# A change to a kernel

A Trainium2 kernel in raw Bass. Each change is traced through the code before it is run; then its result is given, and at the end why.

## The inputs

The reference program's inputs, by name, type and shape:

~~~text
x: float32 [4, 1024, 256]
ctx_1024: float32 [4, 77, 256]
mask_BxS2_bk0: bool [4, 77]
L0_attn_Wq: float32 [128, 256]
L0_attn_bq: float32 [128]
L0_attn_Wk: float32 [128, 256]
L0_attn_bk: float32 [128]
L0_attn_Wv: float32 [128, 256]
L0_attn_bv: float32 [128]
L0_attn_Wo: float32 [256, 128]
L0_attn_bo: float32 [256]
L0_xattn_w_q: float32 [256, 256]
L0_xattn_b_q: float32 [256]
L0_xattn_w_kv: float32 [256, 512]
L0_xattn_b_kv: float32 [512]
L0_xattn_w_out: float32 [256, 256]
L0_xattn_b_out: float32 [256]
L0_ffn_ln_g: float32 [256]
L0_ffn_ln_b: float32 [256]
L0_ffn_w1: float32 [1024, 256]
L0_ffn_w2: float32 [256, 1024]
L1_attn_Wq: float32 [256, 256]
L1_attn_bq: float32 [256]
L1_attn_Wk: float32 [256, 256]
L1_attn_bk: float32 [256]
L1_attn_Wv: float32 [256, 256]
L1_attn_bv: float32 [256]
L1_attn_Wo: float32 [256, 256]
L1_attn_bo: float32 [256]
L1_attn_conv_w: float32 [16, 16, 3]
L1_attn_conv_b: float32 [16]
L1_xattn_ln_x_g: float32 [256]
L1_xattn_ln_x_b: float32 [256]
L1_xattn_ln_l_g: float32 [256]
L1_xattn_ln_l_b: float32 [256]
L1_xattn_q_gamma: float32 [64]
L1_xattn_k_gamma: float32 [64]
L1_xattn_W_q: float32 [256, 256]
L1_xattn_W_kv: float32 [256, 512]
L1_xattn_W_out: float32 [256, 256]
L1_xattn_b_out: float32 [256]
L1_ffn_gate_w: float32 [8, 256]
L1_ffn_w_gate: float32 [8, 256, 352]
L1_ffn_w_up: float32 [8, 256, 352]
L1_ffn_w_down: float32 [8, 352, 256]
L1_ffn_sw_gate: float32 [256, 704]
L1_ffn_sw_up: float32 [256, 704]
L1_ffn_sw_down: float32 [704, 256]
~~~

## The kernel

This version passes the check below. Parts that the changes do not touch are left out, as marked.

~~~python
import math
from contextlib import ExitStack
import concourse.bass as bass
from concourse import mybir
F32 = mybir.dt.float32
F32R = mybir.dt.float32r
BF16 = mybir.dt.bfloat16
F16 = mybir.dt.float16
I32 = mybir.dt.int32
U32 = mybir.dt.uint32
ALU = mybir.AluOpType
ACT = mybir.ActivationFunctionType
AXIS = mybir.AxisListType
P = 128
B = 4
S = 1024
# ... lines 17 to 19 left out
NT = B * TB
# ... lines 21 to 27 left out
        self.sem = sem
        self.base = PRIME
    def at(self, n):
        return self.base + n
# ... lines 32 to 1564 left out
def stage_conv_attention(core, w):
# ... lines 1566 to 1616 left out
    with ExitStack() as ctx:
# ... lines 1618 to 1626 left out
        K = [sb(f"K{i}", [P, DC, S + 2], F32) for i in range(2)]
# ... lines 1628 to 1654 left out
        def turned_mix(b, tile):
            return K[b % 2][:, :, 1 + tile * P:1 + (tile + 1) * P]
# ... lines 1657 to 1663 left out
        with nc.Block() as block:
# ... lines 1665 to 1693 left out
            def _(g):
                for i in range(2):
                    g.memset(K[i][:, :, 0:1], 0.0).then_inc(cleared.sem, 1)
                    g.memset(K[i][:, :, S + 1:S + 2], 0.0).then_inc(cleared.sem, 1)
                g.memset(zeros, 0.0).then_inc(zeros_built.sem, 1)
                def add_taps(hh):
                    b, h = hh // H, hh % H
                    for ch in range(DC):
# ... lines 1702 to 1705 left out
                        g.tensor_scalar(KC[:, ch, :], K[b % 2][:, ch, 1:S + 1], taps[:, ch, 3 * h + 1:3 * h + 2], 1.0,
# ... lines 1707 to 1736 left out
            def _(t):
# ... lines 1738 to 1829 left out
                for u in range(ALL + TAIL):
# ... lines 1831 to 1833 left out
                    if u >= MIX_LAG + 4 and (u - MIX_LAG - 4) % 4 == 0 and (u - MIX_LAG - 4) // 4 < GROUPS * B:
                        if b and at in (5, 9):
                            t.wait_ge(mixT_ready.sem, mixT_ready.at(4 * (b - 1) + (at - 1) // 2))
                        elif b and at in (13, 17):
                            t.wait_ge(added.sem, added.at(4 * (b - 1) + (at - 9) // 2))
                        elif b + 1 < B and at - 1 in NORM_FILL:
                            t.wait_ge(n.xT_ready.sem, n.xT_ready.at(4 * (b + 1) + NORM_FILL[at - 1] + 1))
                        elif b + 1 < B and at - 1 in Q_FILL:
                            t.wait_ge(q_whole.sem, q_whole.at(4 * (b + 1) + Q_FILL[at - 1] + 1))
                        elif b + 1 < B and at - 1 in K_FILL:
                            t.wait_ge(k_ready.sem, k_ready.at(4 * (b + 1) + K_FILL[at - 1] + 1))
                        elif b + 1 < B and at - 1 in V_FILL:
# ... lines 1846 to 1868 left out
            def _(a):
                def tap(hh, ch, k):
# ... lines 1871 to 1877 left out
                    a.activation(tap_of[:, ch, :], K[b % 2][:, ch, k:S + k], ACT.Copy,
# ... lines 1879 to 1906 left out
                def move_keys(b, k, bank):
# ... lines 1908 to 1911 left out
                    a.activation(K[b % 2][:, m, 1 + half * HALF:1 + (half + 1) * HALF], bank,
                                 ACT.Identity, bias=bk[:, m:m + 1]).then_inc(k_ready.sem, 1)
                def move_turned(b, k):
                    a.wait_ge(mix_turned.sem, mix_turned.at(4 * b + k + 1))
                    a.activation(K[b % 2][:, :, 1 + 2 * k * P:1 + (2 * k + 2) * P],
# ... lines 1917 to 1974 left out
            def _(v):
# ... lines 1976 to 2059 left out
                for ch in range(DC):
                    v.tensor_scalar(KC[:, ch, :], K[0][:, ch, 1:S + 1], taps[:, ch, 1:2], None, ALU.mult)\
                        .then_inc(first_taps.sem, 1)
                for ch in range(DC):
                    v.wait_ge(first_taps.sem, first_taps.at(ch + 1))
                    v.scalar_tensor_tensor(KC[:, ch, :], K[0][:, ch, 0:S], taps[:, ch, 0:1], KC[:, ch, :], ALU.mult,
                                           ALU.add).then_inc(first_taps.sem, 1)
                for ch in range(DC):
                    v.wait_ge(first_taps.sem, first_taps.at(DC + ch + 1))
                    v.scalar_tensor_tensor(KC[:, ch, :], K[0][:, ch, 2:S + 2], taps[:, ch, 2:3], KC[:, ch, :], ALU.mult,
# ... lines 2070 to 2134 left out
def stage_latent_attention(core, w):
# ... lines 2136 to 2178 left out
    with ExitStack() as ctx:
# ... lines 2180 to 2370 left out
        with nc.Block() as block:
# ... lines 2372 to 2382 left out
            def _(t):
# ... lines 2384 to 2470 left out
                for b in range(B):
                    for s in range(STEPS):
# ... lines 2473 to 2479 left out
                        elif s < TB + 4:
# ... lines 2481 to 2682 left out
                    v.bn_stats(n.stats[:, tile, :], X[:, TB * b + tile, :]).then_inc(n.stats_done.sem, 1)
                def aggregate(b, tile):
                    v.wait_ge(n.normed.sem, n.normed.at(TB * b))
                    v.wait_ge(n.stats_done.sem, n.stats_done.at(TB * b + tile + 1))
                    v.bn_aggr(n.mv[:, tile, :], n.stats[:, tile, :]).then_inc(n.mv_done.sem, 1)
                def apply(b, tile):
                    v.wait_ge(n.turned.sem, n.turned.at(4 * b))
                    v.wait_ge(n.rstd_ready.sem, n.rstd_ready.at(b + 1))
                    v.tensor_scalar(n.xn[:, tile, :], X[:, TB * b + tile, :], n.mv[:, tile, 0:1],
                                    n.rstd[:, tile:tile + 1], ALU.subtract, ALU.mult).then_inc(n.normed.sem, 1)
                def behind(b, u):
                    if u >= 2 and u % 2 == 0 and (u - 2) // 2 < PAIRS:
                        invert(PAIRS * b + (u - 2) // 2)
                    if u >= 7 and u % 2 and (u - 7) // 2 < PAIRS:
                        add(PAIRS * b + (u - 7) // 2)
                for b in range(B):
                    for s in range(STEPS):
                        if b:
                            behind(b - 1, U + s)
                        if 0 <= s - 2 < TB:
                            normalize_qk(b, s - 2)
                        if TB <= s < TB + 4:
                            value_left(b, 2 * (s - TB))
                            value_left(b, 2 * (s - TB) + 1)
                        if 0 <= s - 3 < TB:
                            qk_low(b, s - 3)
                        if s < TB:
                            add_squares(b, s)
                    for u in range(U):
                        maximum(b, u)
                        behind(b, u)
                        if b + 1 < B and 8 <= u < 12:
                            stats(b + 1, 2 * u - 16)
                            stats(b + 1, 2 * u - 15)
                        if b + 1 < B and 11 <= u < 15:
                            aggregate(b + 1, 2 * u - 22)
                            aggregate(b + 1, 2 * u - 21)
                        if b + 1 < B and 22 <= u < 22 + TB:
                            apply(b + 1, u - 22)
                for s in range(STEPS):
                    behind(B - 1, U + s)
    n.done(B, True)
    cleared.passed(6)
    qk_ready.passed(2 * TILES)
    for k in (qk_summed, raw_ready, squared, sizes, floored, inverse, unit_ready, qk_turned, q_high, k_high, v_summed,
              v_high, v_left, v_middle, v_low, biased):
        k.passed(TILES)
    for k in (scored, masked, own_max, max_ready, probs_ready, probs_high, probs_low, added):
        k.passed(ALL)
    for k in turned:
        k.passed(16 * ALL // 4)
    for k in (mixed, inverted, mixT_ready, projected):
        k.passed(PAIRS * B)
def stage_expert_ffn(core, w, out):
    nc, PS, X = core.nc, core.PS, core.X
    c = core.count
    E, F = 8, 352
    FK = [P, P, F - 2 * P]
    SHARED = E
    ROUTED = 2 * NT + E - 1
    A0, R0, B0 = 0, NT, NT + ROUTED
    K = B0 + NT
    GU = DC * F
# ... lines 2746 to 2752 stand in the diff
    weight_high = c("f_weight_high")
    weight_low = c("f_weight_low")
    weight_low_late = c("f_weight_low_late")
    saved = [c(f"f_saved{b}") for b in range(B)]
    stats_done, mv_done = c("f_stats_done"), c("f_mv_done")
    eps_added, rstd_ready = c("f_eps_added"), c("f_rstd_ready")
    normed = c("f_normed")
    g_turned, xT_ready = c("f_turned"), c("f_xT_ready")
    gated = c("f_gated")
    route = c("f_route_steps")
    route_exp = c("f_route_exp")
    ranked = c("f_ranked")
    spread = c("f_spread", False)
    rows_cleared = c("expert_rows_cleared")
    x_turned, x_high, x_low = c("f_x_turned"), c("f_x_high"), c("f_x_low")
    upped, silu_ready, product = c("f_upped"), c("f_silu"), c("f_product")
    h_turned, h_high, h_low = c("f_h_turned"), c("f_h_high"), c("f_h_low")
    downed = c("f_downed")
    a_added, y_kept, b_added, b_steps = c("f_a_added"), c("f_y_kept"), c("f_b_added"), c("f_b_steps")
    a_in, a_out = [c(f"f_a_in{i}") for i in range(3)], [c(f"f_a_out{i}") for i in range(3)]
    x_in, y_out = [c(f"f_x_in{i}") for i in range(3)], [c(f"f_y_out{i}") for i in range(2)]
    x_first = [c(f"f_x_first{i}", False) for i in range(3)]
    b_in, b_out = [c(f"f_b_in{i}") for i in range(3)], [c(f"f_b_out{i}") for i in range(3)]
    g_in = [c(f"f_g_in{i}", False) for i in range(4)]
    kept = nc.dram_tensor("f_kept_rows", (NT * P, D), F32, kind="Internal").ap()
    xs, ys = core.expert_rows, nc.dram_tensor("f_expert_out", (ROUTED * P, D), F32, kind="Internal").ap()
    result = out.rearrange("b s d -> (b s) d")
    def rows(dram, t):
        return dram[t * P:(t + 1) * P, :]
    with ExitStack() as ctx:
        base = (nc.sbuf_base + 31) // 32 * 32
        arena = nc.sbuf_top - base
        ctx.enter_context(nc.sbuf_tensor("f_arena", [P, arena // 4], F32))
        at = base
        def place(name, shape, dt=F32, where=None):
            nonlocal at
            size = 1
            for s in shape[1:]:
                size *= s
            size = (size * (2 if dt == BF16 else 4) + 31) // 32 * 32
            if where is None:
                where, at = at, at + size
                assert at <= base + arena
            return nc.alloc_sbuf_tensor_at("f_" + name, shape, dt, offset=where)
        high_at = at
        WH = place("weights_high", [P, E + 1, NW], F32R)
        low_at = at
        WL = place("weights_low", [P, E + 1, NW], F32R)
        raw = [place(f"weights_raw{i}", [P, NW], F32, low_at + 4 * NW * i) for i in range(E + 1)]
        xTH = [place(f"xT_high{i}", [P, DC, P], F32R) for i in range(2)]
        xTL = [place(f"xT_low{i}", [P, DC, P], F32R) for i in range(2)]
        silu = place("silu", [P, F])
        prod = [place(f"prod{i}", [P, F]) for i in range(2)]
        hTH, hTL = place("hT_high", [P, 3, P], F32R), place("hT_low", [P, 3, P], F32R)
        tile_at = [at + 4 * D * i for i in range(7)]
        T = [place(f"tile{i}", [P, D]) for i in range(7)]
        share = place("share", [P, 2, NT])
        slots = place("slots", [P, 2, NT], I32)
        te = place("tile_expert", [P, ROUTED], I32)
        tmp_at = high_at + ON_POOL * NW * 4
        def tmp(name, shape, dt=F32):
            nonlocal tmp_at
            size = 1
# ... lines 2816 to 2829 left out
        before_f, before = tmp("before_f", [P, P]), tmp("before", [P, P], BF16)
# ... lines 2831 to 2854 left out
        def split_high(a, n):
            gate(core, a, weight_in[n], weight_in[n].at(16))
            a.activation(WH[:, split_order[n], :], raw[split_order[n]][:], ACT.Copy).then_inc(weight_high.sem, 1)
        def split_low(eng, n, lo, hi, done):
            eng.wait_ge(weight_high.sem, weight_high.at(n + 1))
            eng.tensor_tensor(WL[:, split_order[n], lo:hi], raw[split_order[n]][:, lo:hi],
                              WH[:, split_order[n], lo:hi].bitcast(F32), ALU.subtract).then_inc(done.sem, 1)
        k = 0
        def step(v, ins):
            nonlocal k
            ins.then_inc(route.sem, 1)
            k += 1
            v.wait_ge(route.sem, route.at(k))
        def per_tile(ap):
            return ap.unsqueeze(2).to_broadcast([P, NT, E])
        def per_expert(ap):
            return ap.unsqueeze(1).to_broadcast([P, NT, E])
        logits = PS[:, 7 * BANK:7 * BANK + NT * E].rearrange("p (t e) -> p t e", e=E)
        rank = PS[:, 7 * BANK:7 * BANK + (NT + 1) * E].rearrange("p (t e) -> p t e", e=E)
        def pick_first(v):
            step(v, v.tensor_reduce(top[0][:], logits, AXIS.X, ALU.max))
            step(v, v.tensor_tensor(shifted[:], logits, per_tile(top[0][:]), ALU.subtract))
            step(v, v.scalar_tensor_tensor(cell[:], shifted[:], 0.0, per_expert(number[:]), ALU.is_equal, ALU.mult))
            step(v, v.tensor_reduce(top_at[0][:], cell[:], AXIS.X, ALU.min))
            step(v, v.tensor_tensor(pick[0][:], per_expert(number[:]), per_tile(top_at[0][:]), ALU.is_equal))
            step(v, v.scalar_tensor_tensor(masked[:], pick[0][:], NEG, shifted[:], ALU.mult, ALU.add))
        def pick_second(v):
            step(v, v.tensor_reduce(top[1][:], masked[:], AXIS.X, ALU.max))
            step(v, v.tensor_tensor(lowered[:], masked[:], per_tile(top[1][:]), ALU.subtract))
            step(v, v.scalar_tensor_tensor(cell[:], lowered[:], 0.0, per_expert(number[:]), ALU.is_equal, ALU.mult))
            step(v, v.tensor_reduce(top_at[1][:], cell[:], AXIS.X, ALU.min))
            step(v, v.tensor_tensor(pick[1][:], per_expert(number[:]), per_tile(top_at[1][:]), ALU.is_equal))
            step(v, v.tensor_tensor(chosen[:, 0:NT, :], pick[0][:], pick[1][:], ALU.add))
        HE = E // 2
        end = ends[1][:, HE:HE + E]
        def place_experts(v):
            v.wait_ge(ranked.sem, ranked.at(1))
            step(v, v.tensor_tensor(over[:], rank[:, NT, :].unsqueeze(2).to_broadcast([P, E, NT]),
                                    tile_rows[:].unsqueeze(1).to_broadcast([P, E, NT]), ALU.is_gt))
            step(v, v.tensor_reduce(tiles[:], over[:], AXIS.X, ALU.add))
            step(v, v.tensor_copy(ends[0][:, HE:HE + E], tiles[:]))
            for i in range(3):
                shift, old, new = 1 << i, ends[i % 2], ends[(i + 1) % 2]
                step(v, v.tensor_tensor(new[:, HE:HE + E], old[:, HE:HE + E], old[:, HE - shift:HE - shift + E],
                                        ALU.add))
            step(v, v.tensor_tensor(first_tile[:], end, tiles[:], ALU.subtract))
            step(v, v.tensor_scalar(first_row[:], first_tile[:], float(P), None, ALU.mult))
        def place_rows(v):
            step(v, v.tensor_tensor(where[:], rank[:, 0:NT, :], per_expert(first_row[:]), ALU.add))
            for i in range(2):
                step(v, v.tensor_tensor(cell[:], pick[i][:], where[:], ALU.mult))
                step(v, v.tensor_reduce(slot_f[i][:], cell[:], AXIS.X, ALU.add))
                step(v, v.tensor_copy(slots[:, i, :], slot_f[i][:]))
        def place_tiles(v):
            step(v, v.tensor_tensor(passed[:], tile_number[:].unsqueeze(2).to_broadcast([P, ROUTED, E]),
                                    end.unsqueeze(1).to_broadcast([P, ROUTED, E]), ALU.is_ge))
            step(v, v.tensor_reduce(te_f[:], passed[:], AXIS.X, ALU.add))
            step(v, v.tensor_scalar(te[:], te_f[:], float(E - 1), None, ALU.min))
        def weigh_picks(v):
            v.wait_ge(route_exp.sem, route_exp.at(2))
            step(v, v.tensor_reduce(total[:], scores[:], AXIS.X, ALU.add))
            step(v, v.reciprocal(inv[:], total[:]))
            step(v, v.tensor_tensor(second[:], second_exp[:], inv[:], ALU.mult))
            step(v, v.tensor_tensor(pair_sum[:], inv[:], second[:], ALU.add))
            step(v, v.tensor_scalar(pair_eps[:], pair_sum[:], 1e-20, None, ALU.add))
# ... lines 2920 to 2927 stand in the diff
        high_plan = {i: i + 1 for i in range(ON_POOL)}
        high_plan[16], high_plan[18], high_plan[R0 + 20] = ON_POOL + 1, ON_POOL + 2, E + 1
        def g_bank(k):
            return PS[:, (k % 2) * BANK:(k % 2) * BANK + F]
        def u_bank(k):
            return PS[:, (2 + k % 2) * BANK:(2 + k % 2) * BANK + F]
        xT_bank = PS[:, 4 * BANK:4 * BANK + D]
        hT_bank = PS[:, 5 * BANK:5 * BANK + 3 * P]
        def gate_bank(b, ch):
            return (2 * ch + b % 2) * BANK
        def y_bank(k):
            bank = 6 + (k % 2 if k > R0 else 0)
            return PS[:, bank * BANK:bank * BANK + D]
        def is_routed(k):
            return R0 <= k < B0
        def y_free(eng, k):
            if k >= B0:
                eng.wait_ge(b_added.sem, b_added.at(k - B0 + 1))
            elif k >= R0:
                eng.wait_ge(y_kept.sem, y_kept.at(k - R0 + 1))
            elif k >= 0:
                eng.wait_ge(a_added.sem, a_added.at(k + 1))
        gathered = [T[6], T[2], T[0], T[1]]
        with nc.Block() as block:
            @block.sync
            def _(sp):
                def save(b):
                    sp.dma_start(kept[b * S:(b + 1) * S, :].rearrange("(t p) d -> p t d", p=P),
                                 X[:, TB * b:TB * (b + 1), :]).then_inc(saved[b].sem, 16)
                save(0)
                sp.dma_start(gate_w[:], chunked(w["gate_w"])).then_inc(gate_in.sem, 16)
                load_net(sp, 0)
                for b in range(1, B):
                    save(b)
                for n in range(1, E + 1):
                    load_net(sp, n)
                for s in range(K + 3):
                    k = s - 3
                    if 0 <= k < R0:
                        sp.wait_ge(a_added.sem, a_added.at(k + 1))
                        sp.dma_start(rows(kept, k), T[k % 3][:]).then_inc(a_out[k % 3].sem, 16)
                    if is_routed(k):
                        r = k - R0
                        sp.wait_ge(y_kept.sem, y_kept.at(r + 1))
                        sp.dma_start(rows(ys, r), T[r % 2][:]).then_inc(y_out[r % 2].sem, 16)
                    if B0 <= k < K:
                        t = k - B0
                        sp.wait_ge(b_added.sem, b_added.at(t + 1))
                        sp.dma_start(rows(result, t), T[3 + t % 3][:]).then_inc(b_out[t % 3].sem, 16)
                    if s < R0:
                        if s % TB == 0:
                            sp.wait_ge(saved[s // TB].sem, saved[s // TB].at(16))
                        if s >= 3:
                            sp.wait_ge(a_out[s % 3].sem, a_out[s % 3].at(16 * (s // 3)))
                        sp.dma_start(T[s % 3][:], rows(kept, s)).then_inc(a_in[s % 3].sem, 16)
                    if is_routed(s + 3) and s >= R0:
                        r = s + 3 - R0
                        sp.wait_ge(x_turned.sem, x_turned.at(s + 1))
                        sp.dma_start(T[3 + r % 3][:], rows(xs, r)).then_inc(x_in[r % 3].sem, 16)
                    if B0 <= s < K:
                        t = s - B0
                        if t >= 3:
                            sp.wait_ge(b_out[t % 3].sem, b_out[t % 3].at(16 * (t // 3)))
                        else:
                            sp.wait_ge(x_turned.sem, x_turned.at(B0))
                        sp.dma_start(T[3 + t % 3][:], rows(kept, t)).then_inc(b_in[t % 3].sem, 16)
                    if s == R0 + 4:
                        sp.wait_ge(downed.sem, downed.at(R0))
                        load_net(sp, E + 1)
                for i in range(3):
                    sp.wait_ge(b_out[i].sem, b_out[i].at(16 * len(range(i, NT, 3))))
            @block.gpsimd
            def _(g):
                def unit_norms(b):
                    here = slice(TB * b, TB * (b + 1))
                    gate(core, g, mv_done, mv_done.at(TB * b + TB))
                    g.tensor_scalar(var_eps[:, here], mv[:, here, 1:2].rearrange("p t a -> p (t a)"), 1e-5, 1.0,
                                    ALU.add, ALU.mult).then_inc(eps_added.sem, 1)
                    g.wait_ge(eps_added.sem, eps_added.at(b + 1))
                    g.tensor_tensor(rstd[:, here], var_eps[:, here], core.minus_half[:, 0:TB], ALU.pow)\
                        .then_inc(rstd_ready.sem, 1)
                unit_norms(0)
                unit_norms(1)
                split_low(g, 0, 0, NW, weight_low)
                unit_norms(2)
                unit_norms(3)
                g.memset(before_f[:], 1.0).then_inc(const_built.sem, 1)
                g.memset(every[:], 1.0).then_inc(const_built.sem, 1)
                g.memset(chosen[:, NT, :], 0.0).then_inc(const_built.sem, 1)
                for i in range(2):
                    g.memset(ends[i][:, 0:E // 2], 0.0).then_inc(const_built.sem, 1)
                g.iota(number[:], pattern=[[1, E]], base=-E, channel_multiplier=0,
                       allow_small_or_imprecise_dtypes=True).then_inc(const_built.sem, 1)
                g.iota(tile_rows[:], pattern=[[P, NT]], base=0, channel_multiplier=0,
                       allow_small_or_imprecise_dtypes=True).then_inc(const_built.sem, 1)
                g.iota(tile_number[:], pattern=[[1, ROUTED]], base=0, channel_multiplier=0,
                       allow_small_or_imprecise_dtypes=True).then_inc(const_built.sem, 1)
                g.wait_ge(const_built.sem, const_built.at(8))
                g.affine_select(out=before_f[:], in_=before_f[:], compare_op=ALU.is_gt, fill=0.0,
                                base=0, pattern=[[1, P]], channel_multiplier=-1).then_inc(const_built.sem, 1)
                g.wait_ge(const_built.sem, const_built.at(9))
                g.tensor_copy(before[:], before_f[:]).then_inc(const_built.sem, 1)
                for n in range(1, ON_POOL + 1):
                    split_low(g, n, 0, NW, weight_low)
                g.wait_ge(rows_cleared.sem, rows_cleared.at(16 * 8))
                g.wait_ge(route.sem, route.at(PLACED))
                for t in range(NT):
                    for i in range(2):
                        g.indirect_dma_start(xs[:, :], bass.IndirectOffsetOnAxis(ap=slots[:, i, t:t + 1], axis=0),
                                             X[:, t, :], None).then_inc(spread.sem, 16)
                g.wait_ge(spread.sem, spread.at(16 * 2 * NT))
                for r in range(3):
                    g.dma_start(T[3 + r][:], rows(xs, r)).then_inc(x_first[r].sem, 16)
                split_low(g, E + 1, 0, NW, weight_low)
                for i in range(2):
                    g.wait_ge(y_out[i].sem, y_out[i].at(16 * len(range(i, ROUTED, 2))))
                for t in range(NT):
                    g.wait_ge(b_added.sem, b_added.at(t - 1))
                    for i in range(2):
                        j = (2 * t + i) % 4
                        g.indirect_dma_start(gathered[j][:], None, ys[:, :],
                                             bass.IndirectOffsetOnAxis(ap=slots[:, i, t:t + 1], axis=0))\
                            .then_inc(g_in[j].sem, 16)
            @block.tensor
            def _(t):
                expert = {}
                def turn_half(b, u):
                    if u == 0:
                        t.wait_ge(product.sem, product.at(b - 1))
                    t.wait_ge(normed.sem, normed.at(TB * b + 4 * u + 4))
                    for ch in range(DC):
                        bank = gate_bank(b, ch)
                        t.wait_ge(xT_ready.sem, xT_ready.at(4 * b + 2 * u + ch - 1))
                        for q in range(4):
                            last = t.transpose(PS[:, bank + q * P:bank + (q + 1) * P],
                                               X[:, TB * b + 4 * u + q, ch * P:(ch + 1) * P], core.ident[:])
                        last.then_inc(g_turned.sem, 1)
                def gate_half(b, u):
                    if b == 0 and u == 0:
                        t.wait_ge(gate_in.sem, gate_in.at(16))
                    t.wait_ge(xT_ready.sem, xT_ready.at(4 * b + 2 * u + 2))
                    for q in range(4):
                        col = 7 * BANK + (TB * b + 4 * u + q) * E
                        for ch in range(DC):
# ... lines 3072 to 3083 stand in the diff
                    flat = chosen[:].rearrange("p t e -> p (t e)")
                    at = 7 * BANK
                    t.matmul(PS[:, at:at + (NT + 1) * E], before[:], flat, start=True, stop=False)
                    for shift in range(1, NT + 1):
                        last = t.matmul(PS[:, at + shift * E:at + (NT + 1) * E], every[:],
                                        flat[:, 0:(NT + 1 - shift) * E], start=False, stop=shift == NT)
                    last.then_inc(ranked.sem, 1)
                def turn_x(k):
                    if is_routed(k):
                        r = k - R0
                        if r < 3:
                            t.wait_ge(x_first[r].sem, x_first[r].at(16))
                        else:
                            t.wait_ge(x_in[r % 3].sem, x_in[r % 3].at(16 * (r // 3)))
                        src = T[3 + r % 3]
                    t.wait_ge(x_low.sem, x_low.at(k))
                    for ch in range(DC):
                        cols = slice(ch * P, (ch + 1) * P)
                        if is_routed(k):
                            tile = src[:, cols]
                        else:
                            tile = X[:, k if k < R0 else k - B0, cols]
                        last = t.transpose(xT_bank[:, cols], tile, core.ident[:])
                    last.then_inc(x_turned.sem, 1)
                def weights(parts, k, lo, hi):
                    if is_routed(k):
                        return parts[:, bass.ds(expert[k], 1), lo:hi].rearrange("p a f -> p (a f)")
                    return parts[:, SHARED, lo:hi]
                def up(k):
                    if k == 0:
                        t.wait_ge(weight_low.sem, weight_low.at(1))
                    if k == R0:
                        t.wait_ge(weight_low.sem, weight_low.at(ON_POOL + 1))
                        t.wait_ge(weight_low_late.sem, weight_low_late.at(len(late_split)))
                        t.wait_ge(route.sem, route.at(STEPS))
                    if k == B0:
                        t.wait_ge(weight_low.sem, weight_low.at(ON_POOL + 2))
                    if is_routed(k):
                        expert[k] = t.value_load(te[0:1, k - R0:k - R0 + 1], min_val=0, max_val=E - 1)
                    t.wait_ge(x_low.sem, x_low.at(k + 1))
                    t.wait_ge(product.sem, product.at(k - 1))
                    for ch in range(DC):
                        glo, ulo = ch * F, GU + ch * F
                        high, low = xTH[k % 2][:, ch, :], xTL[k % 2][:, ch, :]
                        first, end = ch == 0, ch == DC - 1
                        t.matmul(g_bank(k), high, weights(WH, k, glo, glo + F), start=first, stop=False)
                        t.matmul(u_bank(k), high, weights(WH, k, ulo, ulo + F), start=first, stop=False)
                        t.matmul(g_bank(k), high, weights(WL, k, glo, glo + F), start=False, stop=False)
                        t.matmul(u_bank(k), high, weights(WL, k, ulo, ulo + F), start=False, stop=False)
                        t.matmul(g_bank(k), low, weights(WH, k, glo, glo + F), start=False, stop=end)
                        last = t.matmul(u_bank(k), low, weights(WH, k, ulo, ulo + F), start=False, stop=end)
                    last.then_inc(upped.sem, 1)
                def turn_h(k):
                    t.wait_ge(product.sem, product.at(k + 1))
                    t.wait_ge(h_low.sem, h_low.at(k))
                    for m in range(3):
                        last = t.transpose(hT_bank[0:FK[m], m * P:(m + 1) * P], prod[k % 2][:, m * P:m * P + FK[m]],
                                           core.ident[:])
                    last.then_inc(h_turned.sem, 1)
                def down(k):
                    t.wait_ge(h_low.sem, h_low.at(k + 1))
                    y_free(t, k - 1 if k <= R0 else k - 2)
                    for m in range(3):
                        lo = 2 * GU + m * D
                        high, low = hTH[0:FK[m], m, :], hTL[0:FK[m], m, :]
                        wh, wl = weights(WH, k, lo, lo + D)[0:FK[m]], weights(WL, k, lo, lo + D)[0:FK[m]]
                        t.matmul(y_bank(k), high, wh, start=m == 0, stop=False)
# ... lines 3151 to 3161 stand in the diff
                    if 0 <= i - 1 < K:
                        turn_h(i - 1)
                    if i == RANKED_AT:
                        rank_rows()
                    if i >= 2:
                        down(i - 2)
            @block.scalar
            def _(a):
                def high_x(k):
                    a.wait_ge(x_turned.sem, x_turned.at(k + 1))
                    a.wait_ge(upped.sem, upped.at(k - 1))
                    a.activation(xTH[k % 2][:].rearrange("p c q -> p (c q)"), xT_bank, ACT.Copy).then_inc(x_high.sem, 1)
                def keep_y(k):
                    r = k - R0
                    a.wait_ge(downed.sem, downed.at(k + 1))
                    if r < 2:
                        a.wait_ge(a_out[r].sem, a_out[r].at(16 * len(range(r, NT, 3))))
                    else:
                        a.wait_ge(y_out[r % 2].sem, y_out[r % 2].at(16 * (r // 2)))
                    a.activation(T[r % 2][:], y_bank(k), ACT.Copy).then_inc(y_kept.sem, 1)
                def keep_half(b, u):
                    for ch in range(DC):
                        a.wait_ge(gated.sem, gated.at(2 * (b - 1) + u + 1))
# ... lines 3185 to 3200 stand in the diff
                    if i == 16:
# ... lines 3202 to 3208 stand in the diff
                    if i < K:
                        a.wait_ge(upped.sem, upped.at(i + 1))
                        a.wait_ge(product.sem, product.at(i))
                        a.activation(silu[:], g_bank(i), ACT.Silu).then_inc(silu_ready.sem, 1)
                    if 0 <= i - 1 < K:
                        a.wait_ge(h_turned.sem, h_turned.at(i))
                        a.wait_ge(downed.sem, downed.at(i - 1))
                        a.activation(hTH[:].rearrange("p c q -> p (c q)"), hT_bank, ACT.Copy).then_inc(h_high.sem, 1)
            @block.vector
            def _(v):
                def low_x(k):
                    v.wait_ge(x_high.sem, x_high.at(k + 1))
                    v.tensor_tensor(xTL[k % 2][:].rearrange("p c q -> p (c q)"), xT_bank,
                                    xTH[k % 2][:].rearrange("p c q -> p (c q)").bitcast(F32), ALU.subtract)\
                        .then_inc(x_low.sem, 1)
                def add_a(k):
                    tile = T[k % 3][:]
                    v.wait_ge(a_in[k % 3].sem, a_in[k % 3].at(16 * (k // 3 + 1)))
                    v.wait_ge(downed.sem, downed.at(k + 1))
                    v.tensor_tensor(tile, y_bank(k), tile, ALU.add).then_inc(a_added.sem, 1)
                def add_b(k):
                    t = k - B0
                    tile = T[3 + t % 3][:]
                    v.wait_ge(b_in[t % 3].sem, b_in[t % 3].at(16 * (t // 3 + 1)))
                    for i in range(2):
                        j = (2 * t + i) % 4
                        v.wait_ge(g_in[j].sem, g_in[j].at(16 * (t // 2 + 1)))
                        v.wait_ge(b_steps.sem, b_steps.at(2 * t + i))
                        v.scalar_tensor_tensor(tile, gathered[j][:], share[:, i, t:t + 1], tile, ALU.mult, ALU.add)\
                            .then_inc(b_steps.sem, 1)
                    v.wait_ge(downed.sem, downed.at(k + 1))
                    v.wait_ge(b_steps.sem, b_steps.at(2 * t + 2))
                    v.tensor_tensor(tile, y_bank(k), tile, ALU.add).then_inc(b_added.sem, 1)
                def measure(b):
                    for t in range(TB * b, TB * (b + 1)):
                        v.bn_stats(stats[:, t, :], X[:, t, :]).then_inc(stats_done.sem, 1)
                    gate(core, v, stats_done, stats_done.at(TB * b + TB))
                    for t in range(TB * b, TB * (b + 1)):
                        v.bn_aggr(mv[:, t, :], stats[:, t, :]).then_inc(mv_done.sem, 1)
                def apply(b):
                    v.wait_ge(saved[b].sem, saved[b].at(16))
                    v.wait_ge(rstd_ready.sem, rstd_ready.at(b + 1))
                    for t in range(TB * b, TB * (b + 1)):
                        v.tensor_scalar(X[:, t, :], X[:, t, :], mv[:, t, 0:1], rstd[:, t:t + 1],
                                        ALU.subtract, ALU.mult).then_inc(normed.sem, 1)
                measure(0)
                measure(1)
                apply(0)
                measure(2)
                apply(1)
# ... lines 3259 to 3274 stand in the diff
                        route_plan[i](v)
                    if i in late_split:
                        split_low(v, *late_split[i], weight_low_late)
                    if i < K:
                        v.wait_ge(silu_ready.sem, silu_ready.at(i + 1))
                        v.wait_ge(h_turned.sem, h_turned.at(i - 1))
                        v.tensor_tensor(prod[i % 2][:], u_bank(i), silu[:], ALU.mult).then_inc(product.sem, 1)
                    if 0 <= i - 1 < K:
                        v.wait_ge(h_high.sem, h_high.at(i))
                        v.tensor_tensor(hTL[:].rearrange("p c q -> p (c q)"), hT_bank,
                                        hTH[:].rearrange("p c q -> p (c q)").bitcast(F32), ALU.subtract)\
                            .then_inc(h_low.sem, 1)
def build(nc, d, out):
    with ExitStack() as ctx:
        core = Core(nc, ctx)
        def sb(name, shape, dt=F32):
            return ctx.enter_context(nc.sbuf_tensor(name, shape, dt))
        core.X = sb("residual_stream", [P, NT, D])
        core.PS = ctx.enter_context(nc.psum_tensor("psum", [P, 8 * BANK], F32))
        core.ident = sb("ident", [P, P])
        core.causal = sb("causal", [P, P])
        core.cross_mask = sb("cross_mask", [P, Z])
        core.head_rows = sb("head_rows", [P, 8])
        core.minus_half = sb("minus_half", [P, 64])
        core.ones = sb("ones", [P, P])
        core.expert_rows = nc.dram_tensor("expert_rows", ((2 * NT + 7) * P, D), F32, kind="Internal").ap()
        stage_setup(core, d["x"])
        core.stage_over()
        def part(prefix):
            return {k[len(prefix):]: v for k, v in d.items() if k.startswith(prefix)}
        stage_causal_attention(core, part("L0_attn_"))
        core.stage_over()
        stage_context_attention(core, dict(part("L0_xattn_"), ctx_T=d["ctx_T"]))
        core.stage_over()
        stage_quantized_ffn(core, part("L0_ffn_"))
        core.stage_over()
        stage_conv_attention(core, part("L1_attn_"))
        core.stage_over(("expert_rows_cleared",))
        stage_latent_attention(core, dict(part("L1_xattn_"), ctx=d["ctx_1024"], keep=d["mask_BxS2_bk0"]))
        core.stage_over(("expert_rows_cleared",))
        stage_expert_ffn(core, part("L1_ffn_"), out)
def laid_out(inputs):
    import numpy as np
    a = {k: np.asarray(v) for k, v in inputs.items()}
    for k in ("L0_attn_Wq", "L0_attn_Wk", "L0_attn_Wv", "L0_attn_Wo", "L0_ffn_w1", "L0_ffn_w2", "L1_attn_Wq",
              "L1_attn_Wk", "L1_attn_Wv", "L1_attn_Wo", "L1_ffn_gate_w"):
        a[k] = a[k].T
    a["ctx_T"] = a["ctx_1024"].reshape(B * Z, D).T
    a["L1_attn_conv_w"] = a["L1_attn_conv_w"].transpose(1, 0, 2)
    def by_partition(m):
        return m.reshape(m.shape[0], m.shape[1] // P, P, m.shape[2]).transpose(0, 2, 1, 3).reshape(m.shape[0], P, -1)
    gate, up = (np.concatenate([a.pop(f"L1_ffn_w_{k}"), a.pop(f"L1_ffn_sw_{k}").reshape(D, 2, -1).transpose(1, 0, 2)])
                for k in ("gate", "up"))
    down = np.concatenate([a.pop("L1_ffn_w_down"), a.pop("L1_ffn_sw_down").reshape(2, -1, D)])
    down = np.pad(down, ((0, 0), (0, -down.shape[1] % P), (0, 0)))
    a["L1_ffn_packed"] = np.concatenate([by_partition(gate), by_partition(up), by_partition(down)], axis=2)
    for k in ("L0_attn_bq", "L0_attn_bk", "L0_xattn_b_q", "L0_xattn_b_kv", "L0_ffn_ln_g", "L0_ffn_ln_b",
              "L1_attn_bq", "L1_attn_bk", "L1_xattn_ln_x_g", "L1_xattn_ln_x_b", "L1_xattn_ln_l_g",
              "L1_xattn_ln_l_b"):
        a[k + "_col"] = a[k].reshape(-1, P).T
    return {k: np.ascontiguousarray(v) for k, v in a.items()}
def kernel(**inputs):
# ... lines 3337 to 3349 left out
~~~

## The check

Each version is built for the chip and then run in the instruction-level simulator with its race detector on. The run must end, and the outputs must be finite and agree with the reference within bounds. A version can fail by a data race, a semaphore race, a deadlock, NaN or inf, wrong values, a read of memory that it has not written, or a refusal by the build. The simulator fills memory that was never written with NaN and refuses most reads of bytes that still belong to an earlier tile. The race detector takes semaphore waits and drains, with what follows from them, as order. Queue order serves between TensorE's matmuls and transposes, except in the row-tile case below; on another engine it does not order a compute instruction's write after an earlier compute instruction's read, whatever the distance. It also counts as data races, when nothing orders them, two engines on one PSUM bank and 32-partition quadrant, reads included; two matmuls from different row tiles of one tiling mode into one bank and quadrant; and two Pool instructions in which different Q7 cores both read or both write the same 16 partitions, the cores being counted from each operand's start partition. A wait on an engine's compute instruction covers its earlier compute instructions. Most reads of SBUF or PSUM bytes last written under another tensor's name are refused, padding included.

## Change 1, to the kernel above

~~~diff
--- before.py
+++ after.py
@@ -2746,7 +2746,7 @@
     NW = 2 * GU + 3 * D
     SCALE = 2.5
     ON_POOL = 6
-    RANKED_AT = 6
+    RANKED_AT = 2
     const_built = c("f_const_built")
     gate_in = c("f_gate_in")
     weight_in = [c(f"f_weight_in{i}") for i in range(E + 2)]
@@ -2920,8 +2920,8 @@
             step(v, v.reciprocal(pair_inv[:], pair_eps[:]))
             for i, prob in enumerate((inv, second)):
                 step(v, v.scalar_tensor_tensor(share[:, i, :], prob[:], SCALE, pair_inv[:], ALU.mult, ALU.mult))
-        route_plan = {4: pick_first, 5: pick_second, 7: place_experts, 8: place_rows, 11: place_tiles,
-                      14: weigh_picks}
+        route_plan = {0: pick_first, 1: pick_second, 3: place_experts, 4: place_rows, 8: place_tiles,
+                      11: weigh_picks}
         CHOSEN, PLACED, TILED, STEPS = 12, 27, 30, 38
         late_split = {18: (ON_POOL + 1, 0, GU), 20: (ON_POOL + 1, GU, NW), 22: (ON_POOL + 2, 0, GU),
                       24: (ON_POOL + 2, GU, NW)}
@@ -3072,12 +3072,6 @@
                             last = t.matmul(PS[:, col:col + E], gate_xT[u][:, ch, q * P:(q + 1) * P],
                                             gate_w[:, ch, :], start=ch == 0, stop=ch == DC - 1)
                     last.then_inc(gated.sem, 1)
-                def gates(b, following):
-                    turn_half(b, 0)
-                    turn_x(following)
-                    turn_half(b, 1)
-                    gate_half(b, 0)
-                    gate_half(b, 1)
                 def rank_rows():
                     t.wait_ge(const_built.sem, const_built.at(10))
                     t.wait_ge(route.sem, route.at(CHOSEN))
@@ -3151,11 +3145,18 @@
                         t.matmul(y_bank(k), high, wl, start=False, stop=False)
                         last = t.matmul(y_bank(k), low, wh, start=False, stop=m == 2)
                     last.then_inc(downed.sem, 1)
-                gates(0, 0)
+                turn_half(0, 0)
+                turn_half(0, 1)
+                turn_x(0)
+                for b in range(1, B):
+                    gate_half(b - 1, 0)
+                    turn_half(b, 0)
+                    gate_half(b - 1, 1)
+                    turn_half(b, 1)
+                gate_half(B - 1, 0)
+                gate_half(B - 1, 1)
                 for i in range(K + 2):
-                    if 0 < i < B:
-                        gates(i, i + 1)
-                    elif i + 1 < K:
+                    if i + 1 < K:
                         turn_x(i + 1)
                     if i < K:
                         up(i)
@@ -3185,16 +3186,15 @@
                         a.wait_ge(g_turned.sem, g_turned.at(4 * b + 2 * u + ch + 1))
                         a.activation(gate_xT[u][:, ch, :], PS[:, gate_bank(b, ch):gate_bank(b, ch) + HALF], ACT.Copy)\
                             .then_inc(xT_ready.sem, 1)
-                def keep_batch(b, following):
+                split_high(a, 0)
+                keep_half(0, 0)
+                keep_half(0, 1)
+                high_x(0)
+                for b in range(1, B):
                     keep_half(b, 0)
-                    high_x(following)
                     keep_half(b, 1)
-                split_high(a, 0)
-                keep_batch(0, 0)
                 for i in range(K + 3):
-                    if 0 < i < B:
-                        keep_batch(i, i + 1)
-                    elif i + 1 < K:
+                    if i + 1 < K:
                         high_x(i + 1)
                     if is_routed(i - 3):
                         keep_y(i - 3)
@@ -3202,7 +3202,7 @@
                         a.wait_ge(route.sem, route.at(STEPS))
                     if i in high_plan:
                         split_high(a, high_plan[i])
-                    if i == 13:
+                    if i == 10:
                         a.wait_ge(route.sem, route.at(CHOSEN))
                         a.activation(scores[:], shifted[:], ACT.Exp).then_inc(route_exp.sem, 1)
                         a.activation(second_exp[:], top[1][:], ACT.Exp).then_inc(route_exp.sem, 1)
@@ -3259,16 +3259,15 @@
                 low_x(0)
                 measure(3)
                 apply(2)
-                low_x(1)
                 apply(3)
                 for i in range(K + 3):
-                    if 0 < i and i + 1 < K:
+                    if i + 1 < K:
                         low_x(i + 1)
                     if 0 <= i - 3 < R0:
                         add_a(i - 3)
                     if i - 3 >= B0:
                         add_b(i - 3)
-                    if i == 4:
+                    if i == 0:
                         v.wait_ge(const_built.sem, const_built.at(10))
                         v.wait_ge(gated.sem, gated.at(2 * B))
                     if i in route_plan:
~~~

### Trace

1. The hunks in order.
   - `RANKED_AT` goes from 6 to 2, so `rank_rows()` moves earlier on the TensorE queue (bank 7, `route`, `ranked`).
   - `route_plan` trips go from 4, 5, 7, 8, 11, 14 to 0, 1, 3, 4, 8, 11 on VectorE; the `CHOSEN, PLACED, TILED, STEPS` constants stay.
   - `gates` is removed.
   - The TensorE preamble now runs every `turn_half` and `gate_half` of all four batches before the main loop, with `turn_x(0)` after batch 0's two turns; the loop calls `turn_x(i + 1)` on every trip with `i + 1 < K` (banks 0 to 4 and 7, `g_turned`, `gated`, `xT_ready`).
   - On ScalarE, `keep_batch` is removed; all `keep_half` calls and `high_x(0)` stand before the loop, and the `Exp` pair moves from trip 13 to 10.
   - On VectorE, `low_x(1)` moves from before the loop into trip 0, and the waits on `const_built` and `gated` move from trip 4 to trip 0.

2. Route step counts. `pick_first` and `pick_second` make 6 + 6 = 12 steps, which is `CHOSEN`. `place_experts` makes 3 + 3 + 2 = 8, giving 20; `place_rows` makes 1 + 2·3 = 7, giving 27 = `PLACED`. `place_tiles` makes 3, giving 30 = `TILED`. `weigh_picks` makes 8, giving 38 = `STEPS`. The order of the plan is unchanged, so the constants still hold.

3. Could the earlier `rank_rows()` block the picks that feed it? On TensorE it stands in trip 2 after `turn_x(3)`, `up(2)` and `turn_h(1)`, and needs `route.at(12)`. VectorE makes those 12 steps in trips 0 and 1, before the product of trip 1, and `turn_h(1)` already waits on `product.at(2)`. `place_experts` in trip 3 then waits on `ranked.at(1)`, whose producer needs no later VectorE work. That part closes by itself.

4. The `Exp` pair. ScalarE waits `route.at(CHOSEN)` in trip 10, long after VectorE trip 1. `weigh_picks` in trip 11 waits `route_exp.at(2)`. No cycle arises between the two.

5. Gate banks for the first two batches. `gate_bank(b, ch)` is `(2 * ch + b % 2) * BANK`, so batch 0 uses banks 0 and 2, batch 1 uses banks 1 and 3. `turn_half(0, 1)` waits `xT_ready.at(4*0 + 2 + ch - 1)`, that is 1 for `ch` 0 and 2 for `ch` 1: ScalarE has finished reading the half that is being overwritten. `turn_half(1, 0)` waits for 3 and 4. Bank sharing is guarded here.

6. `gate_xT[u]` reuse. `keep_half(1, 0)` waits `gated.at(2 * (1 - 1) + 0 + 1)` = 1, and `gate_half(0, 0)` gives that increment before `turn_half(1, 0)` in the new order. `keep_half(1, 1)` waits for 2, given by `gate_half(0, 1)` before `turn_half(1, 1)`. The overwrite of the turned data follows the matmuls that read it.

7. Bank 4 for tile 0. `turn_x(0)` waits `x_low.at(0)`, already met; `X` is normed, since `turn_half(0, 1)` before it waited `normed.at(8)` on the same queue. `high_x(0)` waits `x_turned.at(1)`, and `low_x(0)` waits `x_high.at(1)`. One writer, two ordered readers.

8. Next, what else does `turn_half` wait on in the new place? Its opening lines are unchanged: `if u == 0: t.wait_ge(product.sem, product.at(b - 1))`. By hand:
   - b = 0: `product.at(-1)`, below the base.
   - b = 1: `product.at(0)`, the base itself, no increment needed. The old order used this same value at trip 1.
   - b = 2: `product.at(1)`, one real increment.
   - b = 3: `product.at(2)`, two increments.

9. Who increments `product`? In this stage the printed line is `v.tensor_tensor(prod[i % 2][:], u_bank(i), silu[:], ALU.mult).then_inc(product.sem, 1)`, in VectorE's main loop. For i = 0 it first waits `silu_ready.at(1)`. ScalarE gives that with `a.activation(silu[:], g_bank(i), ACT.Silu)` after `a.wait_ge(upped.sem, upped.at(i + 1))`, that is `upped.at(1)`. `upped` is incremented by `last.then_inc(upped.sem, 1)` at the end of `up(0)`.

10. Where is `up(0)`? In the old code it was in trip 0 of the TensorE loop, and `gates(2, 3)` came in trip 2, after `up(0)` and `up(1)`: `product.at(1)` could be met. In the new code `for b in range(1, B)` runs wholly before `for i in range(K + 2)`, so `turn_half(2, 0)` stands ahead of `up(0)` on the same TensorE stream. A wait on the stream holds all that is behind it; the skill page on TensorE allows only weight loads to be pulled ahead of matmuls in flight, never a later matmul past a blocked wait. `up(0)` therefore cannot issue.

11. Could another path lift the wait? ScalarE is itself in its preamble: `keep_half(2, 0)` waits `g_turned.at(4*2 + 0 + 0 + 1)` = 9, while only `turn_half` of batches 0 and 1 have run, giving 8. VectorE passes `apply(3)` and in trip 0 reaches `low_x(1)`, which waits `x_high.at(2)` from a ScalarE loop not yet entered. Behind it also stands `gated.at(2 * B)` = 8, before the product of trip 0; only `gate_half(0, 0)`, `gate_half(0, 1)` and `gate_half(1, 0)` have run, giving 3. So the vector engine is blocked too, and even a removed wait on one side would not supply `product`. The cycle is closed: `turn_half(2, 0)` → `product` 1 → `silu_ready` 1 → `upped` 1 → `up(0)` → behind `turn_half(2, 0)`.

12. Does something fail before that? Bank 7 is written only by `gate_half` and read after `gated` 8. The weight splits run on their own waits (`weight_high`, `weight_low`), unmoved by the preamble. Pool's `rows_cleared` and `route.at(PLACED)` waits simply never complete. Nothing in the preamble up to batch 2 shows an unordered pair.

13. Weighing. The forecast is a stall on every schedule, in the TensorE preamble at b = 2, since the `product` wait in `turn_half` was meant for gates interleaved with the main loop and now asks for work queued after it. No earlier race or unwritten read is seen, so the deadlock should be what the run meets first.

Verdict before the run: it deadlocks (chance of passing: 2 in 100).

### Result

The version deadlocked.

~~~text
DeadlockException: Deadlock detected!
simulate(): machine quiescent with 13 timeline(s) still parked — deadlock:
  Core 0: PE waits for DVE, DVE waits for ACT, ACT waits for PE.
  The program has branches, so an instruction said to be still to come may never run.
  Core 0: PE is stuck at I-45171 (EventSemaphore, just before kernel.py:3062): f_product (Sem219) is 64 and must be >= 65. DVE I-56083 (TensorTensor, kernel.py:3280) would add 1, but comes 9 instructions after I-56066, where DVE is stuck; 134 more instructions would add to it.
  Core 0: DVE is stuck at I-56066 (TensorTensor, kernel.py:3221): f_x_high (Sem205) is 65 and must be >= 66. ACT I-54495 (Activation, kernel.py:3174) would add 1,
~~~

## Trying a fix

Steps 8 to 11 found it: PE is stuck on `f_product` at 64, needing 65, which is `product.at(1)` of `turn_half(2, 0)`; DVE needs `f_x_high` 66. ACT's line is cut. With every gate ahead of `up(0)`, the `product` wait guards nothing, so it goes.

~~~diff
--- before.py
+++ after.py
@@ -3053,6 +3053,4 @@
                 expert = {}
                 def turn_half(b, u):
-                    if u == 0:
-                        t.wait_ge(product.sem, product.at(b - 1))
                     t.wait_ge(normed.sem, normed.at(TB * b + 4 * u + 4))
                     for ch in range(DC):
~~~

The `xT_ready` waits in `turn_half` already guard bank reuse between batches, and `gate_half(3, 1)` waits for count 16, so ScalarE has read banks 0 to 3 before `up(0)` and `up(1)` write them. Every `keep_half` wait is met by earlier TensorE work. The remaining risk is a left-out placement in SBUF that relied on the old timing, or a fault hidden by the stall; neither is visible. Chance of passing: 88 in 100.

The patched version passed the check.

The run confirms that, with the `product` wait gone, the program ends with correct outputs and no reported race in the simulator; the patched version was not run on a chip. The patch cures the fault and gives up no part of the change and no overlap. The forecast's doubt about a left-out SBUF placement was a guess, which the pass does not bear out. No other printed wait needs mending.

## Why change 1 failed

The rule comes from the code: a wait on an in-order stream must not ask for an increment that only work queued behind it can cause.

In the passing kernel `gates(2, 3)` ran in trip 2, after `up(0)` and `up(1)`. The wait then kept batch b's turns off banks still holding `up(b - 2)`.

A chip would hang too: the Trainium skill's page on debugging hangs names unsatisfiable semaphore waits as a cause. Not run.

The trace in hindsight. Steps 8 to 11 decided it.

Step 11, "even a removed wait on one side would not supply `product`", is false for PE's side: with that wait deleted, the turns, gates and `up(0)` proceed, and the patched version passed.

Step 12, "Bank 7 is written only by `gate_half`", is false: `rank_rows` writes from `at = 7 * BANK`, and `y_bank` gives bank 7 for odd `k > R0`. Both come later, so the verdict stands.

Step 12, "The weight splits run on their own waits (`weight_high`, `weight_low`), unmoved by the preamble", is false: `split_low` waits on `weight_high` alone, and `high_plan` puts `split_high(a, 1)` and the later ones in ScalarE's loop, behind the stuck preamble.

Step 12, "waits simply never complete", misplaces Pool: it stops before both waits, at `split_low(g, 1, ...)`, which needs `weight_high.at(2)` from that loop. Whether `rows_cleared` would be met cannot be told, since its increments are not printed; `route.at(PLACED)` would not be.

The patched version's pass bears out the route counts, the earlier ranking and the gate-bank reuse together, for the simulator; no hunk was run alone.

To carry over. When interleaved work is hoisted ahead of a loop, recompute each wait inside the moved helper and check that no increment it needs depends, directly or through other engines, on work now queued behind it. Before such a wait is dropped, name the buffer it guarded and what orders that buffer in the new place.
